# A change to a kernel

A Trainium2 kernel in Tile for eight cores. Each change is traced through the code before it is run; then its result is given, and at the end why.

## The inputs

From the reference program:

~~~python
kernel_name = 'mk_perceiver_d1_seqx_r4_c0166e'
~~~

The reference program's inputs, by name, type and shape, before any split over the cores:

~~~text
x: bfloat16 [8, 64, 256]
ctx_768: bfloat16 [8, 1601, 192]
L0_xattn_Wq: bfloat16 [256, 1024]
L0_xattn_Wk: bfloat16 [192, 1024]
L0_xattn_Wv: bfloat16 [192, 1024]
L0_xattn_Wo: bfloat16 [1024, 256]
L0_xattn_bo: bfloat16 [256]
L0_attn_norm_w: bfloat16 [256]
L0_attn_x_proj_w: bfloat16 [144, 256]
L0_attn_dt_proj_w: bfloat16 [256, 16]
L0_attn_dt_proj_b: bfloat16 [256]
L0_attn_A_log: bfloat16 [256, 64]
L0_attn_D: bfloat16 [256]
L0_attn_out_proj_w: bfloat16 [256, 256]
L0_ffn_weight: bfloat16 [256, 256]
L0_ffn_bias: bfloat16 [256]
~~~

## The kernel

This version passes the check below.

~~~python
import math
from concourse import mybir
BF = mybir.dt.bfloat16
F = mybir.dt.float32
I32 = mybir.dt.int32
ACT = mybir.ActivationFunctionType
OP = mybir.AluOpType
AX = mybir.AxisListType
KT = 13
LAST = 1601 - 12 * 128
NQ = 32
PW = 416
C0 = 16
def input_shard_spec():
    b = ("core_a", "core_b", "hbm")
    return {"x": (b, None, None), "ctx_768": (b, None, None)}
def kernel(tc, ins, outs):
    nc = tc.nc
    V, S, G, T = nc.vector, nc.scalar, nc.gpsimd, nc.tensor
    out = outs[0]
    sb_cm = tc.sbuf_pool(name="sb", bufs=1)
    sb = sb_cm.__enter__()
    ps_cm = tc.psum_pool(name="ps", bufs=1)
    ps = ps_cm.__enter__()
    tiles = {}
    def tl(shape, dt, name):
        if name not in tiles:
            tiles[name] = sb.tile(shape, dt, name=name)
        return tiles[name]
    def pt(shape, dt, name, tag="gen", bufs=3):
        return ps.tile(shape, dt, name=name, tag=tag, bufs=bufs)
    S.preload_act_table_set("natural_log_exp_and_others")
    x_in = tl([64, 256], BF, "x_in")
    ctx = tl([128, 6, PW], BF, "ctx")
    ctxl = tl([LAST, 200], BF, "ctxl")
    wq = tl([128, 2, 1024], BF, "wq")
    wk = tl([96, 2, 1024], BF, "wk")
    wv = tl([96, 2, 1024], BF, "wv")
    wo = tl([128, 8, 256], BF, "wo")
    bo = tl([1, 256], BF, "bo")
    nw = tl([128, 2], BF, "nw")
    xpd = tl([16, 256], BF, "xpd")
    xbc = tl([128, 256], BF, "xbc")
    dtw = tl([128, 2, 16], BF, "dtw")
    dtb = tl([1, 256], BF, "dtb")
    alog = tl([128, 2, 64], BF, "alog")
    dD = tl([128, 2], BF, "dD")
    opw = tl([128, 2, 256], BF, "opw")
    fw = tl([128, 2, 256], BF, "fw")
    fb = tl([1, 256], BF, "fb")
    idf = tl([128, 128], F, "idf")
    V.memset(idf[:], 0.0)
    G.affine_select(out=idf[:], in_=idf[:], compare_op=OP.not_equal, fill=1.0, base=0,
                    pattern=[[-1, 128]], channel_multiplier=1)
    idb = tl([128, 128], BF, "idb")
    G.tensor_copy(idb[:], idf[:])
    zeros = tl([128, 512], BF, "zeros")
    V.memset(zeros[:], 0.0)
    eps = tl([128, 3], F, "eps")
    V.memset(eps[:, 2:3], -math.log(7.5))
    V.memset(eps[:, 0:1], 1e-5)
    V.memset(eps[:, 1:2], 1e-11)
    V.memset(ctx[:, :, C0 - 1:C0], 1.0)
    V.memset(ctx[:, :, C0 + 384:C0 + 385], 1.0)
    V.memset(ctxl[:, 0:1], 1.0)
    ones1 = tl([1, 64], BF, "ones1")
    V.memset(ones1[:], 1.0)
    idd = tl([64, 2, 64], F, "idd")
    G.tensor_copy(idd[:], idf[0:64, 0:64].unsqueeze(1).to_broadcast([64, 2, 64]))
    onec = tl([128, 1], F, "onec")
    V.memset(onec[:], 1.0)
    def row(nm):
        return ins[nm][:].rearrange("(o d) -> o d", o=1)
    cx = ins["ctx_768"]
    main = cx[0, 0:1536, :].rearrange("(p t) c -> p (t c)", p=128)
    D = nc.sync.dma_start
    D(out=x_in[:], in_=ins["x"][0, :, :])
    D(out=wk[:], in_=ins["L0_xattn_Wk"][:, :].rearrange("(k p) f -> p k f", p=96))
    D(out=wq[:], in_=ins["L0_xattn_Wq"][:, :].rearrange("(k p) f -> p k f", p=128))
    for i in range(2):
        D(out=ctx[:, 3 * i:3 * i + 3, C0:C0 + 384],
          in_=main[:, 1152 * i:1152 * i + 1152].rearrange("p (t c) -> p t c", c=384))
    D(out=ctxl[:, 1:193], in_=cx[0, 1536:1601, :])
    D(out=xpd[:], in_=ins["L0_attn_x_proj_w"][0:16, :])
    D(out=xbc[:], in_=ins["L0_attn_x_proj_w"][16:144, :])
    D(out=dtw[:], in_=ins["L0_attn_dt_proj_w"][:, :].rearrange("(k p) r -> p k r", p=128))
    D(out=opw[:], in_=ins["L0_attn_out_proj_w"][:, :].rearrange("(k p) d -> p k d", p=128))
    with nc.allow_non_contiguous_dma(reason="small vectors"):
        D(out=nw[:], in_=ins["L0_attn_norm_w"][:].rearrange("(k p) -> p k", p=128))
        D(out=dD[:], in_=ins["L0_attn_D"][:].rearrange("(k p) -> p k", p=128))
    D(out=wv[:], in_=ins["L0_xattn_Wv"][:, :].rearrange("(k p) f -> p k f", p=96))
    D(out=wo[:], in_=ins["L0_xattn_Wo"][:, :].rearrange("(k p) d -> p k d", p=128))
    D(out=bo[:], in_=row("L0_xattn_bo"))
    D(out=dtb[:], in_=row("L0_attn_dt_proj_b"))
    D(out=alog[:], in_=ins["L0_attn_A_log"][:, :].rearrange("(k p) n -> p k n", p=128))
    D(out=fw[:], in_=ins["L0_ffn_weight"][:, :].rearrange("(k p) d -> p k d", p=128))
    D(out=fb[:], in_=row("L0_ffn_bias"))
    def ctx_rows(kt, n, aug):
        if kt == 12:
            return ctxl[0:n, 0:193] if aug else ctxl[0:n, 1:193]
        o = C0 + 192 * (kt % 2)
        if not aug:
            return ctx[0:n, kt // 2, o:o + 192]
        return ctx[0:n, kt // 2, o - 1:o + 192] if kt % 2 == 0 else ctx[0:n, kt // 2, o:o + 193]
    def rows_of(kt):
        return 128 if kt < 12 else LAST
    order = tc.manual_schedule(engines={mybir.EngineType.PE})
    order.__enter__()
    st1 = tl([64, 6], F, "st1")
    V.bn_stats(st1[:], x_in[:])
    mv1 = tl([64, 2], F, "mv1")
    V.bn_aggr(mv1[:], st1[:])
    rs1 = tl([64, 1], F, "rs1")
    S.activation(rs1[:], mv1[:, 1:2], ACT.Ln, bias=eps[0:64, 0:1])
    S.activation(rs1[:], rs1[:], ACT.Exp, scale=-0.5)
    xn1 = tl([64, 256], BF, "xn1")
    V.tensor_scalar(xn1[:], x_in[:], mv1[:, 0:1], rs1[:], op0=OP.subtract, op1=OP.mult)
    warm = pt([128, 512], F, "warm")
    for _ in range(6):
        T.matmul(warm[:], lhsT=zeros[:, 0:128], rhs=zeros[:], start=True, stop=True)
    px = pt([128, 2, 64], BF, "px")
    for k in range(2):
        T.transpose(px[:, k, :], xn1[:, k * 128:(k + 1) * 128], idb[0:64, 0:64])
    xn1T = tl([128, 2, 64], BF, "xn1T")
    V.tensor_copy(xn1T[:], px[:])
    wkT = tl([128, 8, 192], BF, "wkT")
    for g in range(2):
        pw = pt([128, 4, 192], BF, "pw")
        for i in range(4):
            hp = 4 * g + i
            for k in range(2):
                T.transpose(pw[:, i, k * 96:(k + 1) * 96], wk[:, k, hp * 128:(hp + 1) * 128], idb[0:96, 0:96])
        (S.copy if g else V.tensor_copy)(wkT[:, 4 * g:4 * g + 4, :], pw[:])
    pq = pt([128, 8, 64], F, "pq")
    for hp in range(8):
        for k in range(2):
            T.matmul(pq[:, hp, :], lhsT=wq[:, k, hp * 128:(hp + 1) * 128], rhs=xn1T[:, k, :],
                     start=(hp == 0 and k == 0), stop=(k == 1), skip_group_check=True)
    qT = tl([128, 8, 64], BF, "qT")
    S.copy(qT[:, 0:4], pq[:, 0:4])
    S.copy(qT[:, 4:8], pq[:, 4:8])
    ctxT = tl([96, 2, KT * 128], BF, "ctxT")
    def ctx_transpose(k0, k1):
        pc = pt([96, 2, 4, 128], BF, "pc")
        for kt in range(k0, k1):
            n = rows_of(kt)
            for k in range(2):
                T.transpose(pc[:, k, kt - k0, 0:n], ctx_rows(kt, n, False)[:, k * 96:(k + 1) * 96], idb[0:n, 0:n])
        for k in range(2):
            for lo, hi, w in ((k0, min(k1, 12), 128), (max(k0, 12), k1, LAST)):
                if lo < hi:
                    src = pc[:, k, lo - k0:hi - k0, 0:w]
                    dst = ctxT[:, k, lo * 128:lo * 128 + (hi - lo) * w].rearrange("p (a b) -> p a b", b=w)
                    V.tensor_copy(dst, src)
    ctx_transpose(0, 4)
    qt = [tl([96, 2, 2, 8, NQ], BF, "qt%d" % i) for i in range(2)]
    for k in range(2):
        for h2 in range(2):
            pqt = pt([96, 8, 64], F, "pqt")
            r = slice(h2 * 64, h2 * 64 + 64)
            for hp in range(8):
                T.matmul(pqt[:, hp, :], lhsT=wkT[r, hp, k * 96:(k + 1) * 96], rhs=qT[r, hp, :],
                         start=(hp == 0), stop=True, skip_group_check=True)
            for i in range(2):
                (V.tensor_copy if h2 else S.copy)(qt[i][:, k, h2], pqt[:, :, i * NQ:(i + 1) * NQ])
    ctx_transpose(4, 6)
    def prep_scan_weights():
        nwf = tl([128, 2], F, "nwf")
        G.tensor_copy(nwf[:], nw[:])
        xbcT = tl([128, 2, 128], BF, "xbcT")
        pp = pt([128, 2, 128], BF, "pp")
        for k in range(2):
            T.transpose(pp[:, k, :], xbc[:, k * 128:(k + 1) * 128], idb[:])
        for k in range(2):
            V.tensor_scalar(xbcT[:, k, :], pp[:, k, :], nwf[:, k:k + 1], None, op0=OP.mult)
        yield
        dtwT = tl([16, 256], BF, "dtwT")
        pd = pt([16, 2, 128], BF, "pd")
        for k in range(2):
            T.transpose(pd[:, k, :], dtw[:, k, :], idb[:])
        V.tensor_copy(dtwT[:], pd[:].rearrange("p k d -> p (k d)"))
        yield
        wdl = tl([128, 2, 256], BF, "wdl")
        pl = pt([128, 2, 256], F, "pl")
        for k in range(2):
            T.matmul(pl[:, k, :], lhsT=xpd[:, k * 128:(k + 1) * 128], rhs=dtwT[:], start=True, stop=True,
                     skip_group_check=True)
        for k in range(2):
            V.tensor_scalar(wdl[:, k, :], pl[:, k, :], nwf[:, k:k + 1], None, op0=OP.mult)
        yield
        opwT = tl([128, 2, 256], BF, "opwT")
        po = pt([128, 2, 256], BF, "po")
        for k in range(2):
            for o in range(2):
                T.transpose(po[:, k, o * 128:(o + 1) * 128], opw[:, o, k * 128:(k + 1) * 128], idb[:])
        dDf = tl([128, 2], F, "dDf")
        G.tensor_copy(dDf[:], dD[:])
        for k in range(2):
            V.tensor_scalar(opwT[:, k, :], po[:, k, :], dDf[:, k:k + 1], None, op0=OP.mult)
        opwp = tl([128, 2, 2, 128], BF, "opwp")
        for o in range(2):
            for h in range(2):
                for f in range(2):
                    src = opw[:, o, f * 128:f * 128 + 128].rearrange("p (r h w j) -> p h w r j", r=4, h=2, w=2)[:, h]
                    G.tensor_copy(opwp[:, o, h, f * 64:f * 64 + 64].rearrange("p (w r j) -> p w r j", w=2, r=4), src)
        yield
        opwS = tl([128, 2, 256], BF, "opwS")
        pn = pt([128, 2, 256], BF, "pn")
        for k in range(2):
            for o in range(2):
                T.transpose(pn[:, k, o * 128:(o + 1) * 128], opwp[:, o, k, :], idb[:])
        V.tensor_copy(opwS[:], pn[:])
        expA = tl([128, 2, 64], BF, "expA")
        S.activation(expA[:], alog[:], ACT.Exp)
        m16 = tl([128, 16], BF, "m16")
        m8 = tl([128, 8], BF, "m8")
        mrh = tl([128, 8], BF, "mrh")
        mg = tl([128, 8], F, "mg")
        with nc.allow_low_precision(reason="zeros and ones"):
            V.tensor_reduce(m16[:], idf[:].rearrange("p (g j) -> p j g", g=8), axis=AX.X, op=OP.add)
            V.tensor_reduce(m8[:], idf[:].rearrange("p (g j) -> p j g", g=16), axis=AX.X, op=OP.add)
            V.tensor_reduce(mrh[:], idf[:].rearrange("p (g j) -> p g j", g=8), axis=AX.X, op=OP.add)
        V.tensor_reduce(mg[:], idf[:].rearrange("p (h g j) -> p g h j", h=2, g=8), axis=AX.XY, op=OP.add)
        mk1 = tl([128, 16, 34], BF, "mk1")
        mk2 = tl([128, 8, 32], BF, "mk2")
        G.tensor_copy(mk1[:], m16[:].unsqueeze(2).to_broadcast([128, 16, 34]))
        G.tensor_copy(mk2[:], m8[:].unsqueeze(2).to_broadcast([128, 8, 32]))
        expAm = tl([128, 2, 8, 64], BF, "expAm")
        for f in range(2):
            G.tensor_tensor(expAm[:, f], expA[:, f].unsqueeze(1).to_broadcast([128, 8, 64]),
                            mrh[:].unsqueeze(2).to_broadcast([128, 8, 64]), op=OP.mult)
        for i in range(2):
            G.memset(tl([128, 4, 128], BF, "lb%d" % i)[:], 0.0)
            G.memset(tl([128, 4, 153], BF, "cbd%d" % i)[:], 0.0)
            G.memset(tl([128, 128], BF, "u%d" % i)[:], 0.0)
            G.memset(tl([128, 2, 34], BF, "dtr%d" % i)[:], 1e36)
    def quantize(src, p, nb, dst, tag):
        am = tl([p, nb], F, "am" + tag)
        V.tensor_reduce(am[:], src, axis=AX.X, op=OP.max, apply_absolute_value=True)
        sc = tl([p, nb], F, "sc" + tag)
        V.tensor_scalar(sc[:], am[:], 1.0 / 7.5, 1e-30, op0=OP.mult, op1=OP.max)
        rc = tl([p, nb], F, "rc" + tag)
        V.reciprocal(rc[:], sc[:])
        v = tl([p, nb, 32], F, "v" + tag)
        V.tensor_tensor(v[:], src, rc[:].unsqueeze(2).to_broadcast([p, nb, 32]), op=OP.mult)
        to_grid(v, p, nb, sc, dst, tag)
    def to_grid(v, p, nb, sc, dst, tag):
        m = tl([p, nb, 32], F, "m" + tag)
        V.tensor_scalar(m[:].bitcast(I32), v[:].bitcast(I32), 0x7F800000, None, op0=OP.bitwise_and)
        V.tensor_scalar(m[:], m[:], 1.0, 1.5 * 2.0 ** 20, op0=OP.max, op1=OP.mult)
        V.scalar_tensor_tensor(v[:], v[:], -(2.0 ** -20), m[:], op0=OP.add, op1=OP.add)
        V.tensor_tensor(v[:], v[:], m[:], op=OP.subtract)
        V.tensor_tensor(dst, v[:], sc[:].unsqueeze(2).to_broadcast([p, nb, 32]), op=OP.mult)
    def prep_ffn_weights():
        wd = tl([128, 2, 256], BF, "wd")
        quantize(fw[:].rearrange("p k (b e) -> p (k b) e", e=32), 128, 16,
                 wd[:].rearrange("p k (b e) -> p (k b) e", e=32), "w")
        yield
        wdT = tl([128, 2, 256], BF, "wdT")
        po = pt([128, 2, 256], BF, "po")
        for k in range(2):
            for o in range(2):
                T.transpose(po[:, k, o * 128:(o + 1) * 128], wd[:, o, k * 128:(k + 1) * 128], idb[:])
        V.tensor_copy(wdT[:], po[:])
    den = tl([128, 8], F, "den")
    def new_u():
        return [pt([128, 2, 256], F, "U", tag="u", bufs=2) for _ in range(2)]
    def ucol(kt):
        return slice(1, 194) if kt % 2 else slice(0, 193)
    def attend(i, work=None, first=0):
        U = new_u()
        p, work = {}, work or iter(())
        def scores(kt):
            n = rows_of(kt)
            if i == 0 and kt in (3, 5):
                ctx_transpose(*((6, 10) if kt == 3 else (10, 13)))
            s = pt([128, 512], F, "s", tag="s", bufs=3)
            for k in range(2):
                T.matmul(s[0:n, :], lhsT=ctxT[:, k, kt * 128:kt * 128 + n],
                         rhs=qt[i][:, k].rearrange("p a b q -> p (a b q)"), start=(k == 0), stop=(k == 1))
            p[kt] = sb.tile([128, 512], BF, name="p", bufs=4)
            S.activation(p[kt][0:n, :], s[0:n, :], ACT.Exp, scale=0.125)
        for kt in range(-2, KT):
            if kt + 2 < KT:
                scores(kt + 2)
            if kt < 0:
                continue
            if kt >= first:
                next(work, None)
            n = rows_of(kt)
            for j in range(4):
                T.matmul(U[j // 2][:, j % 2, ucol(kt)], lhsT=p[kt][0:n, j * 128:(j + 1) * 128],
                         rhs=ctx_rows(kt, n, True), start=(kt == 0 and j % 2 == 0), stop=(kt == KT - 1),
                         skip_group_check=True)
        for _ in work:
            pass
        return U
    def attend_max(i):
        U = new_u()
        for j in range(4):
            qcols = qt[i][:].rearrange("p k a b q -> p k (a b q)")
            mx = tl([128, 4], F, "rowmax")
            sp = []
            for b in range(4):
                w = min(512, 1601 - 512 * b)
                s = pt([128, 512], F, "smax", tag="gen" if b < 3 else "s", bufs=3)
                for k in range(2):
                    T.matmul(s[:, 0:w], lhsT=qcols[:, k, j * 128:(j + 1) * 128],
                             rhs=ctxT[:, k, 512 * b:512 * b + w], start=(k == 0), stop=(k == 1))
                V.tensor_reduce(mx[:, b:b + 1], s[:, 0:w], axis=AX.X, op=OP.max)
                sp.append(s)
            nm = tl([128, 1], F, "nm")
            V.tensor_reduce(nm[:], mx[:], axis=AX.X, op=OP.max)
            V.tensor_scalar(nm[:], nm[:], -0.125, None, op0=OP.mult)
            pr = tl([128, 1601], BF, "pr")
            for b in range(4):
                w = min(512, 1601 - 512 * b)
                S.activation(pr[:, 512 * b:512 * b + w], sp[b][:, 0:w], ACT.Exp, bias=nm[:], scale=0.125)
            for kt in range(KT):
                n = rows_of(kt)
                pp = pt([128, 128], BF, "pp", tag="s", bufs=3)
                T.transpose(pp[0:n, :], pr[:, kt * 128:kt * 128 + n], idb[:])
                p = tl([128, 128], BF, "pT%d" % (kt % 2))
                V.tensor_copy(p[0:n, :], pp[0:n, :])
                T.matmul(U[j // 2][:, j % 2, ucol(kt)], lhsT=p[0:n, :], rhs=ctx_rows(kt, n, True),
                         start=(kt == 0 and j % 2 == 0), stop=(kt == KT - 1), skip_group_check=True)
        return U
    x1 = tl([64, 256], F, "x1")
    lnT = tl([128, 2, 2, 64], BF, "lnT")
    yx = tl([128, 2, 2, 64], BF, "yx")
    def finish_attention(i, U):
        rows = slice(i * NQ, (i + 1) * NQ)
        rden = tl([128, 4], F, "rden%d" % i)
        un = [tl([128, 2, 192], BF, "un%d%d" % (i, b)) for b in range(2)]
        for b in range(2):
            dd = den[:, i * 4 + 2 * b:i * 4 + 2 * b + 2]
            V.tensor_reduce(dd, U[b][:, :, 0:194:193], axis=AX.X, op=OP.add)
            V.reciprocal(rden[:, 2 * b:2 * b + 2], dd)
        for jj in range(2):
            V.tensor_scalar(un[0][:, jj, :], U[0][:, jj, 1:193], rden[:, jj:jj + 1], None, op0=OP.mult)
            S.activation(un[1][:, jj, :], U[1][:, jj, 1:193], ACT.Copy, scale=rden[:, 2 + jj:3 + jj])
        uT = tl([96, 2, 16, NQ], BF, "uTa%d" % i)
        for k in range(2):
            yield
            pu = pt([96, 4, 128], BF, "pu")
            for j in range(4):
                T.transpose(pu[:, j, :], un[j // 2][:, j % 2, k * 96:(k + 1) * 96], idb[:])
            (S.copy if k and i else V.tensor_copy)(uT[:, k].rearrange("p h q -> p (h q)"),
                                             pu[:].rearrange("p a b -> p (a b)"))
        yield
        poT = pt([128, 8, NQ], F, "poT")
        for k in range(2):
            for hp in range(8):
                for h2 in range(2):
                    h = 2 * hp + h2
                    T.matmul(poT[h2 * 64:h2 * 64 + 64, hp, :], lhsT=wv[:, k, h * 64:(h + 1) * 64],
                             rhs=uT[:, k, h2 * 8 + hp, :], start=(k == 0 and hp == 0), stop=(k == 1),
                             skip_group_check=True)
        oT = tl([128, 8, NQ], BF, "oT%d" % i)
        V.tensor_copy(oT[:], poT[:])
        yield
        p1 = pt([64, 256], F, "p1")
        T.matmul(p1[rows], lhsT=ones1[:, 0:NQ], rhs=bo[:], start=True, stop=False)
        T.matmul(p1[rows], lhsT=idb[0:64, rows], rhs=x_in[:], start=False, stop=False)
        for hp in range(8):
            T.matmul(p1[rows], lhsT=oT[:, hp, :], rhs=wo[:, hp, :], start=False, stop=(hp == 7))
        tiles["p1"] = p1
    def scan_front(i, p1):
        rows = slice(i * NQ, (i + 1) * NQ)
        n = str(i)
        st = tl([64, 6], F, "st2")
        V.bn_stats(st[rows], p1[rows])
        mv = tl([64, 2], F, "mv2")
        V.bn_aggr(mv[rows], st[rows])
        fac = tl([64, 2], F, "fac")
        S.activation(fac[rows, 1:2], mv[rows, 1:2], ACT.Ln, bias=eps[rows, 1:2], scale=1.0 + 1e-6)
        S.activation(fac[rows, 0:1], mv[rows, 1:2], ACT.Ln, bias=eps[rows, 0:1])
        S.activation(fac[rows], fac[rows], ACT.Exp, scale=-0.5)
        xr = tl([64, 256], BF, "xr")
        V.tensor_scalar(xr[rows], p1[rows], mv[rows, 0:1], fac[rows, 1:2], op0=OP.subtract, op1=OP.mult)
        S.copy(x1[rows], p1[rows])
        ln2 = tl([64, 256], BF, "ln2")
        G.tensor_scalar(ln2[rows], x1[rows], mv[rows, 0:1], fac[rows, 0:1], op0=OP.subtract, op1=OP.mult)
        yield
        yield
        yield
        px = pt([128, 2, NQ], BF, "pxr")
        for k in range(2):
            T.transpose(px[:, k, :], xr[rows, k * 128:(k + 1) * 128], idb[rows, rows])
        xrT = tl([128, 2, NQ], BF, "xrT" + n)
        V.tensor_copy(xrT[:], px[:])
        wdl, xbcT = tiles["wdl"], tiles["xbcT"]
        yield
        pdt = pt([128, 2, NQ], F, "pdt")
        for kk in range(2):
            T.matmul(pdt[:, kk, :], lhsT=dtb[:, kk * 128:(kk + 1) * 128], rhs=ones1[:, 0:NQ],
                     start=(kk == 0), stop=False, skip_group_check=True)
            for k in range(2):
                T.matmul(pdt[:, kk, :], lhsT=wdl[:, k, kk * 128:(kk + 1) * 128], rhs=xrT[:, k, :],
                         start=False, stop=(k == 1), skip_group_check=True)
        pbc = pt([128, 128], F, "pbc")
        for h in range(2):
            for k in range(2):
                T.matmul(pbc[h * 64:h * 64 + NQ, 0:64], lhsT=xrT[:, k, :], rhs=xbcT[:, k, 0:64],
                         start=(k == 0), stop=(k == 1), skip_group_check=True)
        for h in range(2):
            for k in range(2):
                T.matmul(pbc[h * 64:h * 64 + 64, 64:64 + NQ], lhsT=xbcT[:, k, 64:128], rhs=xrT[:, k, :],
                         start=(k == 0), stop=(k == 1), skip_group_check=True)
        az = tl([128, 2, NQ], F, "az" + n)
        S.activation(az[:], pdt[:], ACT.Abs)
        S.activation(az[:], az[:], ACT.Exp, scale=-1.0)
        S.activation(az[:], az[:], ACT.Ln, bias=1.0)
        dtr = tiles["dtr" + n]
        o = 1 - i
        V.scalar_tensor_tensor(dtr[:, :, 1:NQ + 1 - o], pdt[:, :, o:], 0.0, az[:, :, o:], op0=OP.max, op1=OP.add)
        dt = tl([128, 2, NQ], BF, "dt" + n)
        V.scalar_tensor_tensor(dt[:], pdt[:], 0.0, az[:], op0=OP.max, op1=OP.add)
        xw = tl([128, 2, NQ], BF, "xw" + n)
        G.tensor_tensor(xw[:], xrT[:], nw[:].unsqueeze(2).to_broadcast([128, 2, NQ]), op=OP.mult)
        uT = tl([128, 2, NQ], BF, "uT" + n)
        V.tensor_tensor(uT[:], dt[:], xw[:], op=OP.mult)
        yield
        yield
        pu = pt([128, 2, 128], BF, "puu")
        for h in range(2):
            for f in range(2):
                T.transpose(pu[h * 64:h * 64 + NQ, f, :], uT[:, f, :], idb[:])
        u = tiles["u" + n]
        for h in range(2):
            r = slice(h * 64, h * 64 + NQ)
            V.tensor_copy(u[r].rearrange("p (g j) -> p g j", j=16),
                          pu[r].rearrange("p f (r h j) -> p (f r) h j", h=2, j=16)[:, :, h, :])
        lb, cbd, mg = tiles["lb" + n], tiles["cbd" + n], tiles["mg"]
        for h in range(2):
            r = slice(h * 64, h * 64 + NQ)
            V.tensor_tensor(lb[r, :, h * 64:h * 64 + 64], pbc[r, 0:64].unsqueeze(1).to_broadcast([NQ, 4, 64]),
                            mg[r, 0:4].unsqueeze(2).to_broadcast([NQ, 4, 64]), op=OP.mult)
        for h in range(2):
            r = slice(h * 64, h * 64 + 64)
            S.copy(cbd[r].rearrange("p g (a b) -> p g a b", b=17)[:, :, 0:8, h * 8],
                   pbc[r, 64:64 + NQ].rearrange("p (g t) -> p g t", g=4))
        yield
        pl = pt([128, 2, NQ], BF, "pl2")
        for k in range(2):
            T.transpose(pl[:, k, :], ln2[rows, k * 128:(k + 1) * 128], idb[rows, rows])
        for k in range(2):
            S.copy(lnT[:, k, :, rows], pl[:, k, :].unsqueeze(1).to_broadcast([128, 2, NQ]))
    def scan(i, between=None):
        n = str(i)
        seg = NQ + i
        mk1, mk2, expAm = tiles["mk1"], tiles["mk2"], tiles["expAm"]
        dtr, u, lb, cbd = tiles["dtr" + n], tiles["u" + n], tiles["lb" + n], tiles["cbd" + n]
        rows = slice(i * NQ, (i + 1) * NQ)
        H = tl([128, 128, seg], BF, "H" + n)
        yR = pt([128, 128], F, "yR")
        def outputs(lo, hi):
            for t in range(8):
                for g in range(4):
                    T.matmul(yR[g * 32:g * 32 + 32, lo:hi], lhsT=cbd[:, g, t * 16:t * 16 + 32],
                             rhs=H[:, lo:hi, g * 8 + t + i], start=(t == 0 and lo == 0), stop=(t == 7),
                             skip_group_check=True, tile_position=(0, g * 32))
        for q in range(4):
            f, w = q // 2, q % 2
            E = V if q == 0 and i else G
            bd1 = sb.tile([128, 8, 34], BF, name="bd1", bufs=2)
            E.tensor_tensor(bd1[:, :, 0:seg], mk1[:, w * 8:w * 8 + 8, 0:seg],
                            dtr[:, f, 0:seg].unsqueeze(1).to_broadcast([128, 8, seg]), op=OP.mult)
            bd2 = sb.tile([128, 8, 4, 8], BF, name="bd2", bufs=2)
            uv = u[:, f * 64:f * 64 + 64].rearrange("p (r w j) -> p w r j", r=4, w=2)[:, w]
            E.tensor_tensor(bd2[:], mk2[:].rearrange("p t (r j) -> p t r j", r=4),
                            uv.unsqueeze(1).to_broadcast([128, 8, 4, 8]), op=OP.mult)
            for r in range(4):
                d0 = q * 32 + r * 8
                pa = pt([128, 8, seg], F, "pa", tag="s", bufs=3)
                T.matmul(pa[:], lhsT=expAm[:, f, 2 * r:2 * r + 2, :].rearrange("p h n -> p (h n)"),
                         rhs=bd1[:, :, 0:seg], start=True, stop=True)
                e = sb.tile([128, 8 * seg], BF, name="e", bufs=4)
                S.activation(e[:], pa[:].rearrange("p d t -> p (d t)"), ACT.Exp, scale=-1.0)
                pb = pt([128, 8, seg], F, "pb", tag="u", bufs=2)
                if i:
                    T.matmul(pb[:, :, 0], lhsT=idb[:], rhs=tiles["H0"][:, d0:d0 + 8, NQ - 1],
                             start=True, stop=True, skip_group_check=True)
                for g in range(4):
                    T.matmul(pb[:, :, i + g * 8:i + g * 8 + 8].rearrange("p d t -> p t d"), lhsT=lb[:, g, :],
                             rhs=bd2[:, :, r, :], start=(g == 0 and not i), stop=True, skip_group_check=True)
                V.tensor_tensor_scan(H[:, d0:d0 + 8, :].rearrange("p d t -> p (d t)"), e[:],
                                     pb[:].rearrange("p d t -> p (d t)"), 0.0, op0=OP.mult, op1=OP.add)
            if q == 0 and between:
                between()
            if q == 2:
                outputs(0, 96)
        outputs(96, 128)
        yS = tl([128, 128], BF, "yS")
        V.tensor_copy(yS[:], yR[:])
        pyt = pt([128, 128], BF, "pyt")
        T.transpose(pyt[:], yS[:], idb[:])
        for c in range(2):
            (S.copy if c else V.tensor_copy)(
                yx[:, :, c, rows].rearrange("p h (g t) -> p h g t", g=4),
                pyt[:].rearrange("p (g x h t) -> p x h g t", x=2, h=2, t=8)[:, 0])
    mine = tl([64, 256], BF, "mine")
    px = []
    def terms(w, lhs, stop=False):
        m = w.shape[0]
        T.matmul(px[0][:], lhsT=lhs.rearrange("p c q -> p (c q)"), rhs=w, start=False, stop=stop, skip_group_check=True)
        for c in range(2):
            T.matmul(px[1][c * 64:c * 64 + 64, :], lhsT=lhs[:, c, :], rhs=w[:, c * 128:(c + 1) * 128],
                     start=False, stop=stop, skip_group_check=True)
    def finish_early():
        px[:] = [pt([128, 256], F, "px2", tag="gen", bufs=3), pt([128, 128], F, "px2h", tag="gen", bufs=3)]
        T.matmul(px[0][:], lhsT=idd[:].rearrange("p c q -> p (c q)"), rhs=x1[:], start=True, stop=False,
                 skip_group_check=True)
        for c in range(2):
            T.matmul(px[1][c * 64:c * 64 + 64, :], lhsT=idd[:, c, :], rhs=x1[:, c * 128:(c + 1) * 128],
                     start=True, stop=False, skip_group_check=True)
        for k in range(2):
            terms(tiles["opwT"][:, k, :], lnT[:, k])
    def finish():
        for k in range(2):
            terms(tiles["opwS"][:, k, :], yx[:, k], stop=(k == 1))
        st = tl([128, 6], F, "st3")
        V.bn_stats(st[:], px[0][:])
        mv = tl([128, 2], F, "mv3")
        V.bn_aggr(mv[:], st[:])
        lv = tl([128, 1], F, "lv3")
        rs = tl([128, 2], F, "rs3")
        S.activation(lv[:], mv[:, 1:2], ACT.Ln, bias=eps[:, 0:1])
        S.activation(rs[:, 0:1], lv[:], ACT.Exp, scale=-0.5, bias=eps[:, 2:3])
        S.activation(rs[:, 1:2], lv[:], ACT.Exp, scale=-0.5)
        v = tl([128, 4, 32], F, "vx")
        V.tensor_scalar(v[:].rearrange("p b e -> p (b e)"), px[1][:], mv[:, 0:1], None, op0=OP.subtract)
        am = tl([128, 4], F, "amx")
        V.tensor_reduce(am[:], v[:], axis=AX.X, op=OP.max, apply_absolute_value=True)
        sc = tl([128, 4], F, "scx")
        V.tensor_scalar(sc[:], am[:], rs[:, 0:1], 1e-30, op0=OP.mult, op1=OP.max)
        rc = tl([128, 4], F, "rcx")
        V.reciprocal(rc[:], sc[:])
        V.scalar_tensor_tensor(v[:], v[:], rs[:, 1:2], rc[:].unsqueeze(2).to_broadcast([128, 4, 32]),
                               op0=OP.mult, op1=OP.mult)
        xd = tl([128, 4, 32], BF, "xd")
        to_grid(v, 128, 4, sc, xd[:], "x")
        pxd = pt([128, 2, 64], BF, "pxd")
        T.transpose(pxd[:].rearrange("p c q -> p (c q)"), xd[:].rearrange("p b e -> p (b e)"), idb[:])
        xdT = tl([128, 2, 64], BF, "xdT")
        V.tensor_copy(xdT[:], pxd[:])
        res = px[0][0:64, :]
        T.matmul(res, lhsT=ones1[:], rhs=fb[:], start=False, stop=False, skip_group_check=True)
        for k in range(2):
            T.matmul(res, lhsT=xdT[:, k, :], rhs=tiles["wdT"][:, k, :], start=False, stop=(k == 1),
                     skip_group_check=True)
        V.tensor_copy(mine[:], res)
    def after_attention(i, U):
        yield from finish_attention(i, U)
        yield from scan_front(i, tiles["p1"])
    def run(work):
        for _ in work:
            pass
    def prep():
        yield from prep_scan_weights()
        yield from prep_ffn_weights()
    U0 = attend(0, prep(), 2)
    tail = after_attention(0, U0)
    next(tail)
    U1 = attend(1, tail, 1)
    order.__exit__(None, None, None)
    run(after_attention(1, U1))
    okd = tl([128, 8], F, "okd")
    V.tensor_scalar(okd[:], den[:], 1e-18, None, op0=OP.is_ge)
    V.scalar_tensor_tensor(okd[:], den[:], 1e18, okd[:], op0=OP.is_le, op1=OP.mult)
    okm = tl([128, 1], F, "okm")
    V.tensor_reduce(okm[:], okd[:], axis=AX.X, op=OP.min)
    pok = pt([1, 1], F, "pok")
    T.matmul(pok[:], lhsT=okm[:], rhs=onec[:], start=True, stop=True)
    oki = tl([1, 1], I32, "oki")
    V.tensor_copy(oki[:], pok[:])
    scan(0)
    scan(1, finish_early)
    finish()
    good = nc.values_load(oki[0:1, 0:1], min_val=0, max_val=128)
    with tc.If(good < 128, preferred_fallthrough_block=False):
        for i in range(2):
            run(after_attention(i, attend_max(i)))
            scan(i, finish_early if i else None)
        finish()
    ps_cm.__exit__(None, None, None)
    every = tl([64, 8, 256], BF, "every")
    with tc.collective(replica_groups=[list(range(8))], shared_outs=[every[:]], sems=1) as cc:
        (recv,) = cc.sems
        cc.remote_dma_broadcast_einops(every[:], mine[:], remote_sem=recv, repeat="R p f -> S p R f")
        cc.wait_inc(recv, 16, acquire=[every[:]])
    nc.sync.dma_start(out=out[:, :, :].rearrange("b q d -> q b d"), in_=every[:])
    sb_cm.__exit__(None, None, None)
~~~

## The check

Each version is built for the chip and then run in the instruction-level simulator with its race detector on. The run must end, and the outputs must be finite and agree with the reference within bounds. A version can fail by a data race, a semaphore race, a deadlock, NaN or inf, wrong values, a read of memory that it has not written, or a refusal by the build. The simulator fills memory that was never written with NaN and refuses most reads of bytes that still belong to an earlier tile. Tile gives a tile its slot at its first write; tiles of one tag take their slots in the order in which the code first writes them, while other ready work may be reordered; a deadlock over slots is found when the kernel is built. The race detector takes semaphore waits and drains, with what follows from them, as order. Queue order serves between TensorE's matmuls and transposes, except in the row-tile case below; on another engine it does not order a compute instruction's write after an earlier compute instruction's read, whatever the distance. It also counts as data races, when nothing orders them, two engines on one PSUM bank and 32-partition quadrant, reads included; two matmuls from different row tiles of one tiling mode into one bank and quadrant; and two Pool instructions in which different Q7 cores both read or both write the same 16 partitions, the cores being counted from each operand's start partition. A wait on an engine's compute instruction covers its earlier compute instructions. Most reads of SBUF or PSUM bytes last written under another tensor's name are refused, padding included.

## Change 1, to the kernel above

~~~diff
--- before.py
+++ after.py
@@ -65,8 +65,6 @@
     V.memset(ctxl[:, 0:1], 1.0)
     ones1 = tl([1, 64], BF, "ones1")
     V.memset(ones1[:], 1.0)
-    idd = tl([64, 2, 64], F, "idd")
-    G.tensor_copy(idd[:], idf[0:64, 0:64].unsqueeze(1).to_broadcast([64, 2, 64]))
     onec = tl([128, 1], F, "onec")
     V.memset(onec[:], 1.0)
     def row(nm):
@@ -131,14 +129,15 @@
             for k in range(2):
                 T.transpose(pw[:, i, k * 96:(k + 1) * 96], wk[:, k, hp * 128:(hp + 1) * 128], idb[0:96, 0:96])
         (S.copy if g else V.tensor_copy)(wkT[:, 4 * g:4 * g + 4, :], pw[:])
-    pq = pt([128, 8, 64], F, "pq")
-    for hp in range(8):
-        for k in range(2):
-            T.matmul(pq[:, hp, :], lhsT=wq[:, k, hp * 128:(hp + 1) * 128], rhs=xn1T[:, k, :],
-                     start=(hp == 0 and k == 0), stop=(k == 1), skip_group_check=True)
     qT = tl([128, 8, 64], BF, "qT")
-    S.copy(qT[:, 0:4], pq[:, 0:4])
-    S.copy(qT[:, 4:8], pq[:, 4:8])
+    for g in range(2):
+        pq = pt([128, 4, 64], F, "pq")
+        for i in range(4):
+            hp = 4 * g + i
+            for k in range(2):
+                T.matmul(pq[:, i, :], lhsT=wq[:, k, hp * 128:(hp + 1) * 128], rhs=xn1T[:, k, :],
+                         start=(i == 0 and k == 0), stop=(k == 1), skip_group_check=True)
+        (V.tensor_copy if g else S.copy)(qT[:, 4 * g:4 * g + 4], pq[:])
     ctxT = tl([96, 2, KT * 128], BF, "ctxT")
     def ctx_transpose(k0, k1):
         pc = pt([96, 2, 4, 128], BF, "pc")
@@ -154,16 +153,18 @@
                     V.tensor_copy(dst, src)
     ctx_transpose(0, 4)
     qt = [tl([96, 2, 2, 8, NQ], BF, "qt%d" % i) for i in range(2)]
+    later = []
     for k in range(2):
         for h2 in range(2):
-            pqt = pt([96, 8, 64], F, "pqt")
+            pqt = pt([96, 8, 64], F, "pqt", tag="s", bufs=3) if k else pt([96, 8, 64], F, "pqt")
             r = slice(h2 * 64, h2 * 64 + 64)
             for hp in range(8):
                 T.matmul(pqt[:, hp, :], lhsT=wkT[r, hp, k * 96:(k + 1) * 96], rhs=qT[r, hp, :],
                          start=(hp == 0), stop=True, skip_group_check=True)
-            for i in range(2):
-                (V.tensor_copy if h2 else S.copy)(qt[i][:, k, h2], pqt[:, :, i * NQ:(i + 1) * NQ])
-    ctx_transpose(4, 6)
+            (V.tensor_copy if h2 else S.copy)(qt[0][:, k, h2], pqt[:, :, 0:NQ])
+            later.append((qt[1][:, k, h2], pqt[:, :, NQ:2 * NQ]))
+    for dst, src in later:
+        V.tensor_copy(dst, src)
     def prep_scan_weights():
         nwf = tl([128, 2], F, "nwf")
         G.tensor_copy(nwf[:], nw[:])
@@ -210,6 +211,9 @@
             for o in range(2):
                 T.transpose(pn[:, k, o * 128:(o + 1) * 128], opwp[:, o, k, :], idb[:])
         V.tensor_copy(opwS[:], pn[:])
+        sel = tl([128, 2, 2, 4, 8], BF, "sel")
+        for c in range(2):
+            G.tensor_copy(sel[:, :, c], idf[:].rearrange("p (g x h t) -> p x h g t", x=2, h=2, t=8)[:, 0])
         expA = tl([128, 2, 64], BF, "expA")
         S.activation(expA[:], alog[:], ACT.Exp)
         m16 = tl([128, 16], BF, "m16")
@@ -263,17 +267,20 @@
                 T.transpose(po[:, k, o * 128:(o + 1) * 128], wd[:, o, k * 128:(k + 1) * 128], idb[:])
         V.tensor_copy(wdT[:], po[:])
     den = tl([128, 8], F, "den")
+    def run(work):
+        for _ in work:
+            pass
     def new_u():
         return [pt([128, 2, 256], F, "U", tag="u", bufs=2) for _ in range(2)]
     def ucol(kt):
         return slice(1, 194) if kt % 2 else slice(0, 193)
-    def attend(i, work=None, first=0):
+    def attend(i, work=None, first=0, drain=True):
         U = new_u()
         p, work = {}, work or iter(())
         def scores(kt):
             n = rows_of(kt)
-            if i == 0 and kt in (3, 5):
-                ctx_transpose(*((6, 10) if kt == 3 else (10, 13)))
+            if i == 0 and kt in (2, 4, 7):
+                ctx_transpose(*{2: (4, 6), 4: (6, 10), 7: (10, 13)}[kt])
             s = pt([128, 512], F, "s", tag="s", bufs=3)
             for k in range(2):
                 T.matmul(s[0:n, :], lhsT=ctxT[:, k, kt * 128:kt * 128 + n],
@@ -292,8 +299,8 @@
                 T.matmul(U[j // 2][:, j % 2, ucol(kt)], lhsT=p[kt][0:n, j * 128:(j + 1) * 128],
                          rhs=ctx_rows(kt, n, True), start=(kt == 0 and j % 2 == 0), stop=(kt == KT - 1),
                          skip_group_check=True)
-        for _ in work:
-            pass
+        if drain:
+            run(work)
         return U
     def attend_max(i):
         U = new_u()
@@ -325,9 +332,11 @@
                 T.matmul(U[j // 2][:, j % 2, ucol(kt)], lhsT=p[0:n, :], rhs=ctx_rows(kt, n, True),
                          start=(kt == 0 and j % 2 == 0), stop=(kt == KT - 1), skip_group_check=True)
         return U
-    x1 = tl([64, 256], F, "x1")
+    x1T = tl([128, 2, 2, 64], F, "x1T")
     lnT = tl([128, 2, 2, 64], BF, "lnT")
     yx = tl([128, 2, 2, 64], BF, "yx")
+    mean = tl([128, 128], F, "mean")
+    V.memset(mean[:], 1.0 / 256)
     def finish_attention(i, U):
         rows = slice(i * NQ, (i + 1) * NQ)
         rden = tl([128, 4], F, "rden%d" % i)
@@ -339,14 +348,14 @@
         for jj in range(2):
             V.tensor_scalar(un[0][:, jj, :], U[0][:, jj, 1:193], rden[:, jj:jj + 1], None, op0=OP.mult)
             S.activation(un[1][:, jj, :], U[1][:, jj, 1:193], ACT.Copy, scale=rden[:, 2 + jj:3 + jj])
+        yield
         uT = tl([96, 2, 16, NQ], BF, "uTa%d" % i)
         for k in range(2):
-            yield
             pu = pt([96, 4, 128], BF, "pu")
             for j in range(4):
                 T.transpose(pu[:, j, :], un[j // 2][:, j % 2, k * 96:(k + 1) * 96], idb[:])
             (S.copy if k and i else V.tensor_copy)(uT[:, k].rearrange("p h q -> p (h q)"),
-                                             pu[:].rearrange("p a b -> p (a b)"))
+                                                   pu[:].rearrange("p a b -> p (a b)"))
         yield
         poT = pt([128, 8, NQ], F, "poT")
         for k in range(2):
@@ -357,44 +366,55 @@
                              rhs=uT[:, k, h2 * 8 + hp, :], start=(k == 0 and hp == 0), stop=(k == 1),
                              skip_group_check=True)
         oT = tl([128, 8, NQ], BF, "oT%d" % i)
-        V.tensor_copy(oT[:], poT[:])
-        yield
-        p1 = pt([64, 256], F, "p1")
-        T.matmul(p1[rows], lhsT=ones1[:, 0:NQ], rhs=bo[:], start=True, stop=False)
-        T.matmul(p1[rows], lhsT=idb[0:64, rows], rhs=x_in[:], start=False, stop=False)
-        for hp in range(8):
-            T.matmul(p1[rows], lhsT=oT[:, hp, :], rhs=wo[:, hp, :], start=False, stop=(hp == 7))
+        (S.copy if i else V.tensor_copy)(oT[:], poT[:])
+        yield
+        p1 = pt([128, 2, NQ], F, "p1")
+        for k in range(2):
+            ks = slice(k * 128, k * 128 + 128)
+            T.matmul(p1[:, k, :], lhsT=bo[:, ks], rhs=ones1[:, 0:NQ], start=(k == 0), stop=False, skip_group_check=True)
+            T.matmul(p1[:, k, :], lhsT=x_in[:, ks], rhs=idb[0:64, rows], start=False, stop=False, skip_group_check=True)
+        for k in range(2):
+            for hp in range(8):
+                T.matmul(p1[:, k, :], lhsT=wo[:, hp, k * 128:k * 128 + 128], rhs=oT[:, hp, :],
+                         start=False, stop=(hp == 7), skip_group_check=True)
         tiles["p1"] = p1
     def scan_front(i, p1):
         rows = slice(i * NQ, (i + 1) * NQ)
         n = str(i)
-        st = tl([64, 6], F, "st2")
-        V.bn_stats(st[rows], p1[rows])
-        mv = tl([64, 2], F, "mv2")
-        V.bn_aggr(mv[rows], st[rows])
-        fac = tl([64, 2], F, "fac")
-        S.activation(fac[rows, 1:2], mv[rows, 1:2], ACT.Ln, bias=eps[rows, 1:2], scale=1.0 + 1e-6)
-        S.activation(fac[rows, 0:1], mv[rows, 1:2], ACT.Ln, bias=eps[rows, 0:1])
-        S.activation(fac[rows], fac[rows], ACT.Exp, scale=-0.5)
-        xr = tl([64, 256], BF, "xr")
-        V.tensor_scalar(xr[rows], p1[rows], mv[rows, 0:1], fac[rows, 1:2], op0=OP.subtract, op1=OP.mult)
-        S.copy(x1[rows], p1[rows])
-        ln2 = tl([64, 256], BF, "ln2")
-        G.tensor_scalar(ln2[rows], x1[rows], mv[rows, 0:1], fac[rows, 0:1], op0=OP.subtract, op1=OP.mult)
-        yield
-        yield
-        yield
-        px = pt([128, 2, NQ], BF, "pxr")
-        for k in range(2):
-            T.transpose(px[:, k, :], xr[rows, k * 128:(k + 1) * 128], idb[rows, rows])
+        xs = tl([128, 2, NQ], F, "xs" + n)
+        S.copy(xs[:], p1[:])
+        G.tensor_copy(x1T[:, :, :, rows], xs[:].unsqueeze(2).to_broadcast([128, 2, 2, NQ]))
+        yield
+        pm = pt([128, NQ], F, "pm")
+        for k in range(2):
+            T.matmul(pm[:], lhsT=mean[:], rhs=xs[:, k], start=(k == 0), stop=(k == 1))
+        c = tl([128, 2, NQ], F, "cen" + n)
+        V.tensor_tensor(c[:], xs[:], pm[:].unsqueeze(1).to_broadcast([128, 2, NQ]), op=OP.subtract)
+        sq = tl([128, 2, NQ], F, "sq" + n)
+        V.tensor_tensor(sq[:], c[:], c[:], op=OP.mult)
+        yield
+        pv = pt([128, NQ], F, "pv")
+        for k in range(2):
+            T.matmul(pv[:], lhsT=mean[:], rhs=sq[:, k], start=(k == 0), stop=(k == 1))
+        f2 = tl([128, NQ], F, "f2" + n)
+        S.activation(f2[:], pv[:], ACT.Ln, bias=eps[:, 1:2], scale=1.0 + 1e-6)
+        S.activation(f2[:], f2[:], ACT.Exp, scale=-0.5)
+        f1 = tl([128, NQ], F, "f1" + n)
+        S.activation(f1[:], pv[:], ACT.Ln, bias=eps[:, 0:1])
+        S.activation(f1[:], f1[:], ACT.Exp, scale=-0.5)
         xrT = tl([128, 2, NQ], BF, "xrT" + n)
-        V.tensor_copy(xrT[:], px[:])
+        V.tensor_tensor(xrT[:], c[:], f2[:].unsqueeze(1).to_broadcast([128, 2, NQ]), op=OP.mult)
+        lt = tl([128, 2, NQ], BF, "lt" + n)
+        G.tensor_tensor(lt[:], c[:], f1[:].unsqueeze(1).to_broadcast([128, 2, NQ]), op=OP.mult)
+        G.tensor_copy(lnT[:, :, :, rows], lt[:].unsqueeze(2).to_broadcast([128, 2, 2, NQ]))
         wdl, xbcT = tiles["wdl"], tiles["xbcT"]
+        yield
         yield
         pdt = pt([128, 2, NQ], F, "pdt")
         for kk in range(2):
             T.matmul(pdt[:, kk, :], lhsT=dtb[:, kk * 128:(kk + 1) * 128], rhs=ones1[:, 0:NQ],
                      start=(kk == 0), stop=False, skip_group_check=True)
+        for kk in range(2):
             for k in range(2):
                 T.matmul(pdt[:, kk, :], lhsT=wdl[:, k, kk * 128:(kk + 1) * 128], rhs=xrT[:, k, :],
                          start=False, stop=(k == 1), skip_group_check=True)
@@ -411,15 +431,26 @@
         S.activation(az[:], pdt[:], ACT.Abs)
         S.activation(az[:], az[:], ACT.Exp, scale=-1.0)
         S.activation(az[:], az[:], ACT.Ln, bias=1.0)
+        xw = tl([128, 2, NQ], BF, "xw" + n)
+        G.tensor_tensor(xw[:], xrT[:], nw[:].unsqueeze(2).to_broadcast([128, 2, NQ]), op=OP.mult)
+        dt = tl([128, 2, NQ], BF, "dt" + n)
+        V.scalar_tensor_tensor(dt[:], pdt[:], 0.0, az[:], op0=OP.max, op1=OP.add)
+        uT = tl([128, 2, NQ], BF, "uT" + n)
+        V.tensor_tensor(uT[:], dt[:], xw[:], op=OP.mult)
         dtr = tiles["dtr" + n]
         o = 1 - i
-        V.scalar_tensor_tensor(dtr[:, :, 1:NQ + 1 - o], pdt[:, :, o:], 0.0, az[:, :, o:], op0=OP.max, op1=OP.add)
-        dt = tl([128, 2, NQ], BF, "dt" + n)
-        V.scalar_tensor_tensor(dt[:], pdt[:], 0.0, az[:], op0=OP.max, op1=OP.add)
-        xw = tl([128, 2, NQ], BF, "xw" + n)
-        G.tensor_tensor(xw[:], xrT[:], nw[:].unsqueeze(2).to_broadcast([128, 2, NQ]), op=OP.mult)
-        uT = tl([128, 2, NQ], BF, "uT" + n)
-        V.tensor_tensor(uT[:], dt[:], xw[:], op=OP.mult)
+        V.tensor_copy(dtr[:, :, 1:NQ + 1 - o], dt[:, :, o:])
+        lb, cbd, mg = tiles["lb" + n], tiles["cbd" + n], tiles["mg"]
+        bs = tl([128, 64], BF, "bs" + n)
+        for h in range(2):
+            r = slice(h * 64, h * 64 + NQ)
+            S.copy(bs[r], pbc[r, 0:64])
+            G.tensor_tensor(lb[r, :, h * 64:h * 64 + 64], bs[r].unsqueeze(1).to_broadcast([NQ, 4, 64]),
+                            mg[r, 0:4].unsqueeze(2).to_broadcast([NQ, 4, 64]), op=OP.mult)
+        for h in range(2):
+            r = slice(h * 64, h * 64 + 64)
+            S.copy(cbd[r].rearrange("p g (a b) -> p g a b", b=17)[:, :, 0:8, h * 8],
+                   pbc[r, 64:64 + NQ].rearrange("p (g t) -> p g t", g=4))
         yield
         yield
         pu = pt([128, 2, 128], BF, "puu")
@@ -429,23 +460,10 @@
         u = tiles["u" + n]
         for h in range(2):
             r = slice(h * 64, h * 64 + NQ)
-            V.tensor_copy(u[r].rearrange("p (g j) -> p g j", j=16),
-                          pu[r].rearrange("p f (r h j) -> p (f r) h j", h=2, j=16)[:, :, h, :])
-        lb, cbd, mg = tiles["lb" + n], tiles["cbd" + n], tiles["mg"]
-        for h in range(2):
-            r = slice(h * 64, h * 64 + NQ)
-            V.tensor_tensor(lb[r, :, h * 64:h * 64 + 64], pbc[r, 0:64].unsqueeze(1).to_broadcast([NQ, 4, 64]),
-                            mg[r, 0:4].unsqueeze(2).to_broadcast([NQ, 4, 64]), op=OP.mult)
-        for h in range(2):
-            r = slice(h * 64, h * 64 + 64)
-            S.copy(cbd[r].rearrange("p g (a b) -> p g a b", b=17)[:, :, 0:8, h * 8],
-                   pbc[r, 64:64 + NQ].rearrange("p (g t) -> p g t", g=4))
-        yield
-        pl = pt([128, 2, NQ], BF, "pl2")
-        for k in range(2):
-            T.transpose(pl[:, k, :], ln2[rows, k * 128:(k + 1) * 128], idb[rows, rows])
-        for k in range(2):
-            S.copy(lnT[:, k, :, rows], pl[:, k, :].unsqueeze(1).to_broadcast([128, 2, NQ]))
+            (S.copy if h else V.tensor_copy)(
+                u[r].rearrange("p (g j) -> p g j", j=16),
+                pu[r].rearrange("p f (r h j) -> p (f r) h j", h=2, j=16)[:, :, h, :])
+        yield
     def scan(i, between=None):
         n = str(i)
         seg = NQ + i
@@ -453,8 +471,11 @@
         dtr, u, lb, cbd = tiles["dtr" + n], tiles["u" + n], tiles["lb" + n], tiles["cbd" + n]
         rows = slice(i * NQ, (i + 1) * NQ)
         H = tl([128, 128, seg], BF, "H" + n)
-        yR = pt([128, 128], F, "yR")
+        got = []
         def outputs(lo, hi):
+            if not got:
+                got.append(pt([128, 128], F, "yR"))
+            yR = got[0]
             for t in range(8):
                 for g in range(4):
                     T.matmul(yR[g * 32:g * 32 + 32, lo:hi], lhsT=cbd[:, g, t * 16:t * 16 + 32],
@@ -462,7 +483,7 @@
                              skip_group_check=True, tile_position=(0, g * 32))
         for q in range(4):
             f, w = q // 2, q % 2
-            E = V if q == 0 and i else G
+            E = V if q == 0 else G
             bd1 = sb.tile([128, 8, 34], BF, name="bd1", bufs=2)
             E.tensor_tensor(bd1[:, :, 0:seg], mk1[:, w * 8:w * 8 + 8, 0:seg],
                             dtr[:, f, 0:seg].unsqueeze(1).to_broadcast([128, 8, seg]), op=OP.mult)
@@ -472,12 +493,15 @@
                             uv.unsqueeze(1).to_broadcast([128, 8, 4, 8]), op=OP.mult)
             for r in range(4):
                 d0 = q * 32 + r * 8
-                pa = pt([128, 8, seg], F, "pa", tag="s", bufs=3)
+                pa = pt([128, 8, seg], F, "pa", tag="gen" if tiles["inside"] else "s", bufs=3)
                 T.matmul(pa[:], lhsT=expAm[:, f, 2 * r:2 * r + 2, :].rearrange("p h n -> p (h n)"),
                          rhs=bd1[:, :, 0:seg], start=True, stop=True)
                 e = sb.tile([128, 8 * seg], BF, name="e", bufs=4)
                 S.activation(e[:], pa[:].rearrange("p d t -> p (d t)"), ACT.Exp, scale=-1.0)
-                pb = pt([128, 8, seg], F, "pb", tag="u", bufs=2)
+                if tiles["inside"]:
+                    pb = pt([128, 8, seg], F, "pb")
+                else:
+                    pb = pt([128, 8, seg], F, "pb", tag="u", bufs=2)
                 if i:
                     T.matmul(pb[:, :, 0], lhsT=idb[:], rhs=tiles["H0"][:, d0:d0 + 8, NQ - 1],
                              start=True, stop=True, skip_group_check=True)
@@ -486,39 +510,38 @@
                              rhs=bd2[:, :, r, :], start=(g == 0 and not i), stop=True, skip_group_check=True)
                 V.tensor_tensor_scan(H[:, d0:d0 + 8, :].rearrange("p d t -> p (d t)"), e[:],
                                      pb[:].rearrange("p d t -> p (d t)"), 0.0, op0=OP.mult, op1=OP.add)
+                yield
             if q == 0 and between:
                 between()
             if q == 2:
                 outputs(0, 96)
         outputs(96, 128)
         yS = tl([128, 128], BF, "yS")
-        V.tensor_copy(yS[:], yR[:])
-        pyt = pt([128, 128], BF, "pyt")
-        T.transpose(pyt[:], yS[:], idb[:])
-        for c in range(2):
-            (S.copy if c else V.tensor_copy)(
-                yx[:, :, c, rows].rearrange("p h (g t) -> p h g t", g=4),
-                pyt[:].rearrange("p (g x h t) -> p x h g t", x=2, h=2, t=8)[:, 0])
+        V.tensor_copy(yS[:], got[0][:])
+        pyt = pt([128, 2, 2, NQ], F, "pyt")
+        T.matmul(pyt[:].rearrange("p h c t -> p (h c t)"), lhsT=yS[:],
+                 rhs=tiles["sel"][:].rearrange("p h c g t -> p (h c g t)"), start=True, stop=True)
+        V.tensor_copy(yx[:, :, :, rows], pyt[:])
     mine = tl([64, 256], BF, "mine")
     px = []
-    def terms(w, lhs, stop=False):
-        m = w.shape[0]
-        T.matmul(px[0][:], lhsT=lhs.rearrange("p c q -> p (c q)"), rhs=w, start=False, stop=stop, skip_group_check=True)
-        for c in range(2):
-            T.matmul(px[1][c * 64:c * 64 + 64, :], lhsT=lhs[:, c, :], rhs=w[:, c * 128:(c + 1) * 128],
-                     start=False, stop=stop, skip_group_check=True)
     def finish_early():
         px[:] = [pt([128, 256], F, "px2", tag="gen", bufs=3), pt([128, 128], F, "px2h", tag="gen", bufs=3)]
-        T.matmul(px[0][:], lhsT=idd[:].rearrange("p c q -> p (c q)"), rhs=x1[:], start=True, stop=False,
-                 skip_group_check=True)
-        for c in range(2):
-            T.matmul(px[1][c * 64:c * 64 + 64, :], lhsT=idd[:, c, :], rhs=x1[:, c * 128:(c + 1) * 128],
+        for k in range(2):
+            T.matmul(px[0][:, k * 128:k * 128 + 128], lhsT=x1T[:, k].rearrange("p c q -> p (c q)"), rhs=idf[:],
+                     start=(k == 0), stop=False, skip_group_check=True)
+            T.matmul(px[1][k * 64:k * 64 + 64, :], lhsT=x1T[:, k, 0, :], rhs=idf[:],
                      start=True, stop=False, skip_group_check=True)
-        for k in range(2):
-            terms(tiles["opwT"][:, k, :], lnT[:, k])
+        terms(tiles["opwT"], lnT, False)
+    def terms(w, lhs, stop):
+        for k in range(2):
+            T.matmul(px[0][:], lhsT=lhs[:, k].rearrange("p c q -> p (c q)"), rhs=w[:, k], start=False,
+                     stop=(stop and k == 1), skip_group_check=True)
+        for k in range(2):
+            for c in range(2):
+                T.matmul(px[1][c * 64:c * 64 + 64, :], lhsT=lhs[:, k, c, :], rhs=w[:, k, c * 128:(c + 1) * 128],
+                         start=False, stop=(stop and k == 1), skip_group_check=True)
     def finish():
-        for k in range(2):
-            terms(tiles["opwS"][:, k, :], yx[:, k], stop=(k == 1))
+        terms(tiles["opwS"], yx, True)
         st = tl([128, 6], F, "st3")
         V.bn_stats(st[:], px[0][:])
         mv = tl([128, 2], F, "mv3")
@@ -553,16 +576,19 @@
     def after_attention(i, U):
         yield from finish_attention(i, U)
         yield from scan_front(i, tiles["p1"])
-    def run(work):
-        for _ in work:
-            pass
     def prep():
         yield from prep_scan_weights()
         yield from prep_ffn_weights()
+    def both(*works):
+        for w in works:
+            yield from w
     U0 = attend(0, prep(), 2)
     tail = after_attention(0, U0)
     next(tail)
-    U1 = attend(1, tail, 1)
+    tiles["inside"] = True
+    scan0 = both(tail, scan(0))
+    U1 = attend(1, scan0, 1, False)
+    tiles["inside"] = False
     order.__exit__(None, None, None)
     run(after_attention(1, U1))
     okd = tl([128, 8], F, "okd")
@@ -574,14 +600,14 @@
     T.matmul(pok[:], lhsT=okm[:], rhs=onec[:], start=True, stop=True)
     oki = tl([1, 1], I32, "oki")
     V.tensor_copy(oki[:], pok[:])
-    scan(0)
-    scan(1, finish_early)
+    run(scan0)
+    run(scan(1, finish_early))
     finish()
     good = nc.values_load(oki[0:1, 0:1], min_val=0, max_val=128)
     with tc.If(good < 128, preferred_fallthrough_block=False):
         for i in range(2):
             run(after_attention(i, attend_max(i)))
-            scan(i, finish_early if i else None)
+            run(scan(i, finish_early if i else None))
         finish()
     ps_cm.__exit__(None, None, None)
     every = tl([64, 8, 256], BF, "every")
~~~

### Trace

1. Hunks in order.
- `idd` goes.
- `pq` becomes two [128,4,64] tiles of tag gen; the second is evacuated by V.
- `pqt` for k=1 moves to tag s; the `qt[1]` copies are deferred into `later`.
- `ctx_transpose(4,6)` moves into `scores`.
- `sel` [128,2,2,4,8] BF is written by G.
- `attend` gains `drain`; `x1` becomes `x1T` [128,2,2,64] F; `mean` is new.
- `p1` is transposed to [128,2,32], and layer norm statistics come from matmuls with `mean`.
- `bs` is new and `lb` moves to G; half of the `u` copy goes to S.
- `scan` becomes a generator, with `pa`/`pb` in gen while `inside`; `yR` is written late, and `pyt` is a matmul with `sel`.
- `terms` and `finish_early` are rewritten; the driver interleaves `scan(0)` with `attend(1)`.

2. `pq`: for g=0 and g=1, `start=(i == 0 and k == 0)` clears the bank's bits once, and i=1..3 overwrite on clear bits and then add. `qT[:, 4*g:4*g+4]` covers 0:4 and 4:8. Every byte is written once before `pqt` reads it.

3. `pqt`: 8*64*4 = 2048 B, one bank. k=0 holds two gen slots and k=1 two s slots until the `later` copies. Can PE wait in a cycle? scores(0) takes the third s slot. scores(1) needs a release, which needs V copies that depend only on `pqt` matmuls already ahead in PE order. There is no cycle. The row tile (0:64 or 64:128) is fixed within each `pqt`, so no bank gets two row tiles.

4. `ctxT` coverage: columns 0..3 come first. scores(2) adds 4,5; scores(4) adds 6..9; scores(7) adds 10..12. scores(6) and scores(10) come later than their writers. For (10,13) the copies are 10..11 at 128 wide and 12 at 65 wide, as written by the transposes. Nothing unwritten is read.

5. Generator trips in attend(1), first=1, so kt=1..12 gives 12 nexts. `next(tail)` stops after `un`, releasing U0 before the new U. kt=1: both `pu`; kt=2: `poT`; kt=3: `p1` and `xs`; kt=4: `pm`; kt=5: `pv`, `xrT`; kt=6: empty; kt=7: `pdt`, `pbc`; kt=8: empty; kt=9: `puu`; kt=10..12: tail ends and scan(0) does q=0, r=0,1,2. The rest runs after `run(after_attention(1, U1))` with `inside` False. The name is set before scan(0) first runs, and later reads find False.

6. Gen slots there: `pdt`, `pbc`, `puu` fit three. In scan(0), `pa` is freed by the S Exp and `pb` by the V scan; both need only earlier PE work. `e` has 4 buffers, freed by the V scans. After the exit, `pb` takes tag u once U1's readers, in `finish_attention(1)`, are done. In scan(1) `px2` and `px2h` hold two gen slots, `yR` the third; `pyt` takes the slot after `V.tensor_copy(yS[:], got[0][:])`, which needs only finished `outputs`. `pxd` follows likewise. In the If, `inside` is still False, and the scan comes after attend_max's three gen tiles have been read, so the two do not overlap in need. No slot deadlock.

7. `p1`: k=0 starts with bo and clears the bank; k=1's bo overwrites on clear bits. `lhsT=x_in[:, ks]`, K=64, against `idb[0:64, rows]` gives x_in transposed; `wo[:, hp, ks]` against `oT[:, hp, :]` gives [128,32]. The K=1, K=64 and K=128 matmuls all start at row 0, so there is no second row tile. Values equal the former `p1` transposed.

8. Statistics: `mean` is written by V with 1/256 before use; two K=128 matmuls sum 256 features and put the mean on every partition. `c` takes one PSUM input. `pv` is the mean of squares; `f2` keeps `scale=1.0 + 1e-6` and eps column 1, `f1` keeps column 0. eps is filled on 128 partitions. `lnT[:, :, :, rows]` gets [128,2,2,32]. G reads only `c`, `f1`, `xs`, `lt`, all SBUF, which the Trainium skill's PSUM page (GpSimd cannot touch PSUM) requires.

9. `dtr`: for i=0, o=1: columns 1:32 from dt[1:32]; for i=1: columns 1:33 from dt[0:32]. Column 0 keeps 1e36. Same rounding, both BF.

10. `lb` on G: `bs[r]` is written by S on 0:32 and 64:96, exactly the rows read. Suspicion: `G.memset` of `lb0` starts at partition 0, so core 4 writes 64..79, while the h=1 `tensor_tensor` starts at 64 and core 0 writes them. The Trainium skill's GPSIMD page says consecutive Pool instructions are no barrier between cores, and calls for a semaphore wait. Is there a wait? For `lb1` one follows indirectly: PE reads `lb0`, written by G after the memset, in scan(0), then makes `pbc` for i=1, which S copies to `bs`. For `lb0` no such detour shows: its input chain is PE, V, S. But the write-after-write is a dependency on one tile, which Tile records and for which it generates the semaphores. This rests on Tile's own wait, so a residue of doubt stays.

11. `u`: V reads `pu` partitions 0:32, S reads 64:96; different quadrants, and Tile orders two engines on one bank anyway. `pbc` is read by S alone.

12. `pdt`: dtb for kk=0 clears, dtb for kk=1 overwrites, then both accumulate. Sound.

13. `sel`: idf columns split g4 x2 h2 t8, x=0, giving 1 at row 32g+8h+t. Then `pyt[d,h,c,g,t]` is yS at that row, which the former transpose picked. The x=1 rows now meet a zero weight, so they must be finite. In `cbd`, entries sit at 17a+8h; the window at 16t also catches a=t+1 at offset t+17+8h, a finite product of C and H, and the rest is memset zero. All 128 rows of `yR` are written by four g groups. No NaN arises. `outputs(96,128)` finds its columns' bits cleared at lo=0.

14. `finish_early`: `x1T[:, k]` as (c q) against `idf` gives x1 at columns k*128; k=1 has start False on clear bits. `px[1]` rows k*64 get `x1T[:, k, 0, :]`, i.e. columns k*128 of x1, each start in its own quadrants. Both operands are F. `terms` only adds, and `finish` continues on the same tiles. `x1T` has both row halves by then, since `after_attention(1)` precedes.

15. bd1, bd2 on V in scan(0) q=0 have both inputs from partition 0. `H0` is complete in code order before scan(1) reads column 31. Space grows by a few KiB only.

16. Weighing: no certain fault. The riskiest new access is the Pool write of `lb0` at start 64 after the full memset; it closes on Tile's tracked write-after-write. A data race there is the only alternative of note. The forecast is a pass.

Verdict before the run: it passes the check (chance of passing: 73 in 100).

### Result

The version passed the check.

## Why change 1 passed

A near version read memory that it had not written, or went out of bounds:

~~~text
concourse.bass_interp.WorkerFailure: Worker process crashed during simulation: 1 (exit code 1), 2 (exit code 1), 3 (exit code 1), 4 (exit code 1), 5 (exit code 1), 6 (exit code 1), 7 (exit code 1), 8 (exit code 1)
Worker 1 raised RuntimeError: Attempt to read data for psum tensor pbc_730 (id: 55) accessed memory that's potentially conflicting with
- pn_427 (line 31, id: 30)
- pu_583 (line 31, 
~~~

From that version to this one:

~~~diff
--- before.py
+++ after.py
@@ -443,7 +443,7 @@
         lb, cbd, mg = tiles["lb" + n], tiles["cbd" + n], tiles["mg"]
         bs = tl([128, 64], BF, "bs" + n)
-        S.copy(bs[:], pbc[:, 0:64])
         for h in range(2):
             r = slice(h * 64, h * 64 + NQ)
+            S.copy(bs[r], pbc[r, 0:64])
             G.tensor_tensor(lb[r, :, h * 64:h * 64 + 64], bs[r].unsqueeze(1).to_broadcast([NQ, 4, 64]),
                             mg[r, 0:4].unsqueeze(2).to_broadcast([NQ, 4, 64]), op=OP.mult)
@@ -587,6 +587,6 @@
     next(tail)
     tiles["inside"] = True
-    scan0 = scan(0)
-    U1 = attend(1, both(tail, scan0), 1, False)
+    scan0 = both(tail, scan(0))
+    U1 = attend(1, scan0, 1, False)
     tiles["inside"] = False
     order.__exit__(None, None, None)
~~~

The place most exposed is `pbc`. Its matmuls write columns 0:64 only on partitions `h * 64:h * 64 + NQ`, that is 0:32 and 64:96. Rows 32:64 and 96:128 of those columns are never written under this name, and the bank still holds what earlier tiles of tag gen left.

What keeps that read right is `S.copy(bs[r], pbc[r, 0:64])`, with `r` cut to exactly the written rows; `G.tensor_tensor` then reads only `bs[r]`. The `cbd` copy reads columns 64:96 on 0:64 and 64:128, all written.

The near version copied `pbc[:, 0:64]` whole. Its message names a read of `pbc_730` that conflicts with `pn_427` and `pu_583`, earlier users of those bytes; the instruction is not printed, but only the `bs` and `cbd` copies read `pbc`, and the `cbd` copy reads written bytes alone, so the differing copy is the reader. The deciding rule, from the check's text and the message: most reads of bytes last written under another tensor's name are refused.

The other difference, `scan0 = both(tail, scan(0))`, keeps the joined generator alive after `attend` returns. With `drain` False and 12 nexts, step 5's count reaches `scan(0)` inside the loop either way. In the near version nothing holds `both(tail, scan0)` after that return, so Python closes it and with it the inner `scan0`, and the later `run(scan0)` would emit nothing. That is a second fault by the code, but it does not touch the reads of `pbc`, so it is not tied to this message.

On a chip. No chip run of this version is shown, and a pass in the simulator leaves that open.

The trace in hindsight. The forecast was right. Step 10 came nearest to the near version's fault: its "exactly the rows read" compares the rows of `bs` that S writes with those that G reads. No step compares the rows read from `pbc` with the rows its matmuls wrote, and the closing step ranked the Pool write of `lb0` as the riskiest access instead.

The pass settles the `lb0` doubt in the simulator only; step 10 had closed it on Tile's own wait for a write after a write on one tile.

To carry over. When a read of a partly written PSUM tile is moved or copied to SBUF, check that its partition slice equals the rows the matmuls wrote, since the slot's other rows still belong to earlier tiles.
